# A change to a kernel

A Trainium2 kernel in raw Bass. Each change is traced through the code before it is run; then its result is given, and at the end why.

## The inputs

From the reference program:

~~~python
kernel_name = 'mk_decoder_preln_d4_seqx_r8_9ecb3f'
~~~

The reference program's inputs, by name, type and shape:

~~~text
x: float32 [32, 128, 128]
ctx_768: float32 [32, 120, 96]
mask_BxS2_bk0: bool [32, 120]
mask_BxS_bf1: bool [32, 128]
mask_BxS2_bf1: bool [32, 120]
L0_attn_in_proj: float32 [128, 64]
L0_attn_out_proj: float32 [64, 128]
L0_attn_frequencies: float32 [64]
L0_attn_decays: float32 [64]
L0_attn_ss_W: float32 [128, 128]
L0_attn_ss_b: float32 [128]
L0_attn_gate_W: float32 [128, 128]
L0_attn_gate_b: float32 [128]
L0_attn_fin_W: float32 [128, 128]
L0_attn_fin_b: float32 [128]
L0_xattn_Wq: float32 [128, 128]
L0_xattn_bq: float32 [128]
L0_xattn_Wk: float32 [96, 128]
L0_xattn_bk: float32 [128]
L0_xattn_Wv: float32 [96, 128]
L0_xattn_bv: float32 [128]
L0_xattn_Wo: float32 [128, 128]
L0_xattn_bo: float32 [128]
L0_xattn_ln_gamma: float32 [128]
L0_xattn_ln_beta: float32 [128]
L0_ffn_router_w: float32 [8, 128]
L0_ffn_w_gate: float32 [8, 128, 512]
L0_ffn_w_up: float32 [8, 128, 512]
L0_ffn_w_down: float32 [8, 512, 128]
L1_attn_Wproj: float32 [128, 384]
L1_attn_bproj: float32 [384]
L1_attn_W0: float32 [8, 8]
L1_attn_ln_g: float32 [8]
L1_attn_ln_b: float32 [8]
L1_attn_gn_g: float32 [128]
L1_attn_gn_b: float32 [128]
L1_attn_Wout: float32 [128, 128]
L1_attn_bout: float32 [128]
L1_xattn_ln_x_g: float32 [96]
L1_xattn_ln_x_b: float32 [96]
L1_xattn_ln_l_g: float32 [128]
L1_xattn_ln_l_b: float32 [128]
L1_xattn_qn_g: float32 [64]
L1_xattn_kn_g: float32 [64]
L1_xattn_Wq: float32 [128, 128]
L1_xattn_Wkv: float32 [256, 96]
L1_xattn_Wlkv: float32 [256, 128]
L1_xattn_Wo: float32 [128, 128]
L1_xattn_bo: float32 [128]
L1_ffn_gate_w: float32 [64, 128]
L1_ffn_gate_b: float32 [64]
L1_ffn_w1: float32 [64, 88, 128]
L1_ffn_w2: float32 [64, 128, 88]
L1_ffn_w3: float32 [64, 88, 128]
L1_ffn_ws1: float32 [176, 128]
L1_ffn_ws2: float32 [128, 176]
L1_ffn_ws3: float32 [176, 128]
L2_attn_W_qkv: float32 [384, 128]
L2_attn_W_out: float32 [128, 128]
L2_attn_b_out: float32 [128]
L2_xattn_Wq: float32 [128, 128]
L2_xattn_Wk: float32 [96, 128]
L2_xattn_Wv: float32 [96, 128]
L2_xattn_W_film_in: float32 [128, 256]
L2_xattn_b_film_in: float32 [256]
L2_xattn_W_film_out: float32 [128, 256]
L2_xattn_b_film_out: float32 [256]
L2_xattn_g_norm_in: float32 [128]
L2_xattn_b_norm_in: float32 [128]
L2_xattn_g_norm_out: float32 [128]
L2_xattn_b_norm_out: float32 [128]
L2_xattn_g_ffn: float32 [128]
L2_xattn_b_ffn: float32 [128]
L2_xattn_W1: float32 [128, 512]
L2_xattn_b1: float32 [512]
L2_xattn_W2: float32 [512, 128]
L2_xattn_b2: float32 [128]
L2_xattn_log_dt: float32 [128]
L2_xattn_A_re: float32 [128, 64]
L2_xattn_A_im: float32 [128, 64]
L2_xattn_C_re: float32 [128, 64]
L2_xattn_C_im: float32 [128, 64]
L2_xattn_D_skip: float32 [128]
L2_xattn_mod_gate: float32 []
L2_ffn_router_w: float32 [8, 128]
L2_ffn_actor_w1: float32 [50, 128]
L2_ffn_actor_b1: float32 [50]
L2_ffn_actor_w2: float32 [6, 50]
L2_ffn_actor_b2: float32 [6]
L2_ffn_gate_w: float32 [8, 336, 128]
L2_ffn_up_w: float32 [8, 336, 128]
L2_ffn_down_w: float32 [8, 128, 336]
L3_attn_gamma: float32 [128]
L3_attn_w_qkv: float32 [128, 3072]
L3_attn_w_out: float32 [1024, 128]
L3_xattn_q_w: float32 [128, 128]
L3_xattn_q_b: float32 [128]
L3_xattn_kv_w: float32 [96, 256]
L3_xattn_kv_b: float32 [256]
L3_xattn_proj_w: float32 [128, 128]
L3_xattn_proj_b: float32 [128]
L3_ffn_W_up: float32 [512, 128]
L3_ffn_W_down: float32 [128, 512]
L3_ffn_W_q: float32 [512, 128]
L3_ffn_keys: float32 [4, 64, 2, 64]
L3_ffn_down_embed: float32 [512, 128]
L3_ffn_up_embed: float32 [512, 128]
~~~

## The kernel

This version passes the check below. Parts that the changes do not touch are left out, as marked.

~~~python
from collections import namedtuple
from contextlib import ExitStack, contextmanager
import numpy as np
import concourse.bass as bass
from concourse import mybir
F32 = mybir.dt.float32
BF16 = mybir.dt.bfloat16
I32 = mybir.dt.int32
U8 = mybir.dt.uint8
U32 = mybir.dt.uint32
ALU = mybir.AluOpType
ACT = mybir.ActivationFunctionType
AX = mybir.AxisListType
NB, S, D = 32, 128, 128
SC, DC = 120, 96
P = 128
EPS = 1e-5
DMA = 16
def row(t, i):
    return t[:, bass.ds(i, 1), :].rearrange("p a n -> p (a n)")
# ... lines 21 to 25 left out
    def restart(self):
        self.eng.sem_clear(self.sem)
        self.n = 0
# ... lines 29 to 40 left out
        def sb(name, shape, dt=F32):
            return ctx.enter_context(nc.sbuf_tensor(f"{label}_{name}", shape, dt))
        def ps(name, shape, dt=F32):
            return ctx.enter_context(nc.psum_tensor(f"{label}_{name}", shape, dt))
# ... lines 45 to 49 left out
def norm_vector(R, dve, s):
    dve.tensor_scalar(R.vareps[:], R.stats[:, :, 1], EPS, None, ALU.add).then_inc(s.var_ready, 1)
    dve.wait_ge(s.rstd_ready, 1)
    dve.scalar_tensor_tensor(out=R.shift[:], in0=R.stats[:, :, 0], scalar=-1.0, in1=R.rstd[:],
                             op0=ALU.mult, op1=ALU.mult).then_inc(s.shift_ready, 1)
    dve.wait_ge(s.shift_ready, 1)
# ... lines 56 to 58 left out
def normalised(R, dve, i, out):
    return dve.tensor_scalar(out, row(R.x, i), R.rstd[:, bass.ds(i, 1)], R.shift[:, bass.ds(i, 1)],
                             ALU.mult, ALU.add)
# ... lines 62 to 76 left out
        last = dve.bn_stats(R.bn[:, r], row(R.x, i * 2 + r))
    chain(last)
    for r in range(2):
        last = dve.bn_aggr(R.aggr[:, r], R.bn[:, r])
    chain(last)
    return dve.tensor_copy(pair(R.stats, i), R.aggr[:, 0:2])
PHASES, LAYOUTS = [], []
def transposed(a, n, *axes):
    return np.ascontiguousarray(np.transpose(a[n], axes or None))
# ... lines 86 to 89 left out
def load(sp, A, sem, pairs):
    for tile, name in pairs:
        sp.dma_start(tile[:], A[name]).then_inc(sem, DMA)
U = 2
def held(i, n=U):
# ... lines 95 to 97 left out
PER = 4
def skewed(eng, depth, n=NB, per=PER):
# ... lines 100 to 131 left out
def after(eng, sem, count):
    if not isinstance(count, int) or count > 0:
        eng.wait_ge(sem, count)
class Steps(Chain):
    def mark(self, ins):
        self.n += 1
        ins.then_inc(self.sem, 1)
        return self.n
    def need(self, n):
        self.eng.wait_ge(self.sem, n)
# ... lines 142 to 144 left out
    for part in TWO_PI:
        chain(dve.scalar_tensor_tensor(out=arg, in0=n, scalar=-part, in1=arg, op0=ALU.mult, op1=ALU.add))
    chain(dve.tensor_scalar(arg, arg, 3.1415925, -3.1415925, ALU.min, ALU.max))
def flip_vector(R, dve, s, T):
    E = T.router.shape[1]
# ... lines 150 to 157 left out
def flip_tensor(R, pe, s, T):
    E = T.router.shape[1]
# ... lines 160 to 170 left out
def flip_scalar(R, act, s, T):
    with act.Fori(0, NB // 4 // U) as i:
        for u, b, n in held(i):
            act.wait_ge(s.xT_psum, n)
            act.activation(T.xT[:, u], T.p_t[:, u], ACT.Copy)
            act.activation(row(T.xTall[:].rearrange("p (g r) t -> p g (r t)", r=4), b), T.p_t[:, u], ACT.Copy).then_inc(s.xT_ready, 1)
FLIP = "var_ready rstd_ready shift_ready vchain w_in xhat_ready xT_psum xT_ready logits_psum logits_ready "
def flip_buffers(sb, ps, router, p_t, p_r):
    T = Named()
    T.router = router
    T.xhat = sb("f_xhat", [P, U, 4, P])
    T.xTall = sb("f_xTall", [P, NB, P])
    T.xT, T.logits = sb("f_xT", [P, U, 4 * P]), sb("f_logits", [P, NB, router.shape[1]])
    T.p_t, T.p_r = p_t, p_r
    return T
def all_row_stats(R, dve, chain):
# ... lines 187 to 195 left out
EXPERTS = "wexp_in0 wexp_in1 gate_psum up_psum silu_ready h_ready+2 down_psum out_added+2 "
G, NG = 4, NB // 4
def experts_buffers(sb, ps, E, FC, FP, names, cw):
    NW = min(E, 2)
    X = Named()
    X.E = E
    X.FC = FC
    X.FP = FP
    X.names = names
    X.cw = cw
    X.NW = NW
    X.wg = sb("wg", [P, NW, FC * FP])
    X.wu = sb("wu", [P, NW, FC * FP])
    X.wd = sb("wd", [FP, NW, FC * P])
    X.sg = sb("sg", [FP, 2, G * P])
    X.h = sb("h", [FP, 2, FC, G * P])
    X.table = sb("table", [FP, 1])
    X.p_g = ps("p_g", [P, 2, 512])
    X.p_u = ps("p_u", [P, 2, 512])
    X.p_o = ps("p_o", [P, 2, 512])
    X.landed = 3 * DMA
    return X
def experts_sync(sp, A, s, X):
    def expert(e, w):
# ... lines 220 to 229 left out
def experts_tensor(R, pe, s, X, T):
# ... lines 231 to 253 left out
def experts_scalar(R, act, s, X):
    act.activation(X.table[:], R.ones[0:X.FP, 0:1], ACT.Silu)
    with act.Fori(0, X.E * NG // 2) as g:
        for k in range(2 * X.FC):
            act.wait_ge(s.gate_psum, g * (2 * X.FC) + (k + 1))
            act.wait_ge(s.h_ready, g * (2 * X.FC) + (k + 1))
            act.activation(X.sg[:, k % 2], X.p_g[0:X.FP, k % 2], ACT.Silu).then_inc(s.silu_ready, 1)
def experts_vector(R, dve, s, X):
# ... lines 262 to 280 left out
def l0_attn(nc, R, A):
    NS, GROUP = 64, 32
    kernel_rows = nc.dram_tensor("kernel_rows", (P, 2 * S), F32, kind="Internal").ap()
    with phase(nc, "l0_attn", SSM + "var_ready rstd_ready shift_ready w_in vchain decay_ready phase_ready trig_ready envelope_ready "
# ... lines 285 to 292 left out
        arg, turns, env, coef = sb("arg", [NS, S]), sb("turns", [NS, S]), sb("env", [NS, S]), sb("coef", [NS, P])
        kpad, toep = sb("kpad", [P, 2 * S]), sb("toep", [P, P, S])
        xall, y = sb("xall", [P, NB, D]), sb("y", [P, NB, D])
        work = sb("work", [P, 7 * U * 256])
        xhat, yrow, xyT, gates, prod = (work[:, a * U * 256:(a + n) * U * 256].rearrange("p (u c) -> p u c", u=U)
                                        for a, n in ((0, 1), (1, 1), (2, 2), (4, 2), (6, 1)))
        xhat, yrow = (t.rearrange("p u (r c) -> p u r c", r=2) for t in (xhat, yrow))
        M = ssm_buffers(sb, work)
        skips = sb("skips", [P, COARSE])
        p_conv = ps("p_conv", [P, 2, GROUP, 32])
        p_t, p_g = ps("p_t", [P, U, 512]), ps("p_g", [P, U, 512])
        p_o = p_conv[:].rearrange("p g j b -> p (g j b)").rearrange("p (k c) -> p k c", c=512)[:, 0:U]
        toeplitz = bass.AP(kernel_rows.tensor, 0, [[1, P], [2 * S, P], [1, S]])
        with nc.Block() as block:
            @block.sync
            def _(sp):
                load(sp, A, s.w_in, [(freq, "L0_attn_frequencies"), (decay, "L0_attn_decays"), (times, "c_times"),
# ... lines 310 to 312 left out
                ssm_sync(sp, A, s, M)
                sp.wait_ge(s.padded, 1)
                sp.dma_start(kernel_rows, kpad[:]).then_inc(s.kernel_out, DMA)
                sp.wait_ge(s.kernel_out, DMA)
                sp.dma_start(toep[:], toeplitz).then_inc(s.toeplitz_in, DMA)
                sp.wait_ge(s.ssm_padded, COARSE)
                sp.dma_start(R.ssm_rows, M.kpad[:]).then_inc(s.rows_out, DMA)
                sp.wait_ge(s.rows_out, DMA)
            @block.gpsimd
            def _(pool):
                norm_pool(R, pool, s)
                pool.wait_ge(s.conv_copied, 4)
                with pool.Fori(0, NB // 2 // U) as i:
                    for u, b, n in held(i):
                        pool.wait_ge(s.xhat_ready, n)
                        pool.tensor_copy(yrow[:, u], pair(y, b)).then_inc(s.y_ready, 1)
            @block.vector
            def _(dve):
# ... lines 331 to 342 left out
                norm_vector(R, dve, s)
                chain(dve.memset(kpad[:, S:2 * S], 0.0))
                dve.wait_ge(s.kernel_psum, 1)
                dve.tensor_copy(kpad[:, 0:S], p_t[:, 0, 0:S]).then_inc(s.padded, 1)
                with dve.Fori(0, NB) as i:
                    normalised(R, dve, i, row(xall, i)).then_inc(s.all_normal, 1)
                ssm_tables(dve, chain, s, M)
                chain(dve.memset(skips[:], 0.0))
                chain(dve.tensor_copy(skips[:, 0:1], M.skip[:]))
                with dve.Fori(0, NB // 2 // U) as i:
                    chain.restart()
                    for u, b, n in held(i):
                        pair_normalised(R, dve, b, xhat[:, u]).then_inc(s.xhat_ready, 1)
                    for u, b, n in held(i):
                        dve.wait_ge(s.gelu_ready, n)
                        dve.tensor_tensor(prod[:, u], gates[:, u, 0:256], gates[:, u, 256:512], ALU.mult).then_inc(s.prod_ready, 1)
                        chain(dve.tensor_tensor(pair(R.x, b), pair(R.x, b), finb[:].unsqueeze(1).broadcast_to((P, 2, P)), ALU.add))
                    ssm_lags(dve, chain, M, i)
                    dve.tensor_tensor(M.kpad[:, S - 1:S], M.kpad[:, S - 1:S], skips[:, bass.ds(i, 1)], ALU.add).then_inc(s.ssm_padded, 1)
                    for u, b, n in held(i):
                        dve.wait_ge(s.out_psum, n)
                        chain(dve.tensor_tensor(pair(R.x, b), pair(R.x, b), side(p_o[:, u, 0:256]), ALU.add))
                        chain(pair_stats(R, dve, b, chain))
            @block.scalar
            def _(act):
                act.wait_ge(s.w_in, 11 * DMA)
                act.activation(rate[:, 1:2], decay[:], ACT.Exp).then_inc(s.decay_ready, 1)
                act.wait_ge(s.envelope_ready, 1)
                act.activation(env[:], env[:], ACT.Exp).then_inc(s.trig_ready, 1)
                act.wait_ge(s.phase_ready, 1)
                act.activation(arg[:], arg[:], ACT.Sin, scale=0.5).then_inc(s.trig_ready, 1)
# ... lines 374 to 388 left out
            def _(pe):
# ... lines 390 to 401 left out
                with pe.Fori(0, NB // 2 // U) as i:
# ... lines 403 to 409 left out
                    for u, b, n in held(i):
                        pe.wait_ge(s.xyT_ready, n)
                        pe.matmul(p_g[:, u, 0:256], gateW[:], xyT[:, u, 0:256], start=True, stop=True)
                        pe.matmul(p_g[:, u, 256:512], ssW[:], xyT[:, u, 256:512], start=True, stop=True).then_inc(s.gates_psum, 1)
                    for u, b, n in held(i):
# ... lines 415 to 417 left out
                        mm.then_inc(s.out_psum, 1)
PHASES.append(l0_attn)
LAYOUTS.append(lambda a: {
    "L0_attn_frequencies": column(a, "L0_attn_frequencies"), "L0_attn_decays": column(a, "L0_attn_decays"),
    "c_times": np.ascontiguousarray(np.broadcast_to(np.arange(S - 1, -1, -1, dtype=np.float32), (64, S))),
    "L0_attn_in_proj": transposed(a, "L0_attn_in_proj"), "L0_attn_out_proj": a["L0_attn_out_proj"],
# ... lines 424 to 435 stand in the diff
        xhat, xT, cT = sb("xhat", [P, 2, P]), sb("xT", [P, 2, P]), sb("cT", [DC + 1, 2, SC])
        qp, qpo, qn, qT, sq = sb("qp", [P, 2, P]), sb("qpo", [P, PER, P]), sb("qn", [P, 2, P]), sb("qT", [P, 2, P]), sb("sq", [P, P])
        kTm, va, ksq = sb("kTm", [P, PER, SUB, SC]), sb("va", [P, PER, H, 32]), sb("ksq", [P, P])
        sums, norms, powers, kscale = sb("sums", [P, PER, 2]), sb("norms", [P, PER, 2]), sb("powers", [P, PER, 2]), sb("kscale", [P, PER])
# ... lines 440 to 445 stand in the diff
            def _(sp):
                load(sp, A, s.w_in, [(wq, "L0_xattn_Wq"), (wo, "L0_xattn_Wo"), (bq, "L0_xattn_bq"), (bo, "L0_xattn_bo"),
                                     (gam, "L0_xattn_ln_gamma"), (bet, "L0_xattn_ln_beta"), (head4, "c_head4")])
# ... lines 449 to 459 stand in the diff
                    for b, u in item(0):
                        after(pool, s.kT_psum, b - 1)
                        pool.tensor_copy(cT[:, u % 2], row(R.ctxT, b)).then_inc(s.ctx_ready, 1)
                    for b, u in item(4):
                        pool.tensor_tensor(xb[:, u % 2], row(R.x, b), bet[:], ALU.add).then_inc(s.xb_ready, 1)
                    for b, u in item(1):
# ... lines 466 to 468 left out
                        pool.tensor_tensor(qpo[:, u], qp[:, u % 2], bo[:], ALU.add).then_inc(s.qpo_ready, 1)
# ... lines 470 to 559 left out
            def _(pe):
                pe.wait_ge(s.w_in, 11 * DMA)
                for item in skewed(pe, 5):
# ... lines 563 to 598 left out
                    for b, u in item(4):
                        pe.matmul(p_c[:, 256:384], headsT[:, u % 2], wo[:], start=True, stop=True).then_inc(s.out_psum, 1)
                    for b, u in item(3):
                        pe.wait_ge(s.exp_ready, b * 2 + 2)
# ... lines 603 to 606 left out
                        mm.then_inc(s.av_psum, 1)
PHASES.append(l0_xattn)
LAYOUTS.append(lambda a: {
    **{n: a[n] for n in ("L0_xattn_Wq", "L0_xattn_Wk", "L0_xattn_Wv", "L0_xattn_Wo")},
# ... lines 611 to 670 stand in the diff
    PAIRS = NB // 2
    with phase(nc, "l1_attn", "var_ready rstd_ready shift_ready w_in blocks_ready composed vchain xhat_ready xT_psum xT_ready proj_psum proj_read "
                   "sq1_ready var1_ready std1_ready outer1_ready states1_psum part1_read z2_ready sq2_ready var2_ready std2_ready "
                   "outer2_ready states2_psum part2_read sums_ready mean_psum centred_ready sq3_ready squares_ready sqmean_psum gnvar_ready gnstd_ready "
                   "ctx_ready ctxT_psum ctxT_ready out_psum out_taken xb_ready") as (s, sb, ps):
# ... lines 676 to 679 left out
        xhat, xT = sb("xhat", [P, W]), sb("xT", [P, W])
# ... lines 681 to 687 left out
        p_s, p_t, p_c, p_o, p_m = ps("p_s", [P, 2, 2, 512]), ps("p_t", [P, 512]), ps("p_c", [P, 512]), ps("p_o", [P, 512]), ps("p_m", [P, 512])
# ... lines 689 to 691 left out
        def wide(t):
            return t.unsqueeze(2).broadcast_to((P, 2 * H, HD))
# ... lines 694 to 701 left out
            def _(sp):
                load(sp, A, s.w_in, [(wT, "L1_attn_Wkq_T"), (bqk, "L1_attn_bkq"), (wout, "L1_attn_Wout"), (bd, "L1_attn_W0"),
                                     (bdm, "c_blocks8"), (bout, "L1_attn_bout"), (upper, "c_upper"),
                                     (g, "L1_attn_ln_g"), (lnb, "L1_attn_ln_b"), (gng, "L1_attn_gn_g"), (gnb, "L1_attn_gn_b")])
                sp.dma_start(wproj[:, 0:3 * P], A["L1_attn_Wproj"]).then_inc(s.w_in, DMA)
                sp.dma_start(bproj[:, 0:3 * P], A["L1_attn_bproj"]).then_inc(s.w_in, DMA)
            @block.gpsimd
            def _(pool):
                norm_pool(R, pool, s)
                pool.wait_ge(s.composed, 2)
                for item in skewed(pool, 3, PAIRS):
                    for b, u in item(2):
                        after(pool, s.out_taken, b)
                        pool.tensor_tensor(side(xb[:]), pair(R.x, b), both(bout), ALU.add).then_inc(s.xb_ready, 1)
# ... lines 716 to 918 left out
def l1_xattn(nc, R, A, xb, ys, xTall):
    H, HD, K = 2, 64, P + SC
    N, TOP, CAP, FAR, CLEAR = 64, 6, 64, 8192, 4
    SLOTS, WIDE = N * CAP, D + 2
# ... lines 923 to 930 left out
        ctxt, m4, mneg, onesb = sb("ctxt", [SC, NB, DC]), sb("m4", [1, NB, SC // 4], U32), sb("mneg", [1, NB, SC], BF16), sb("onesb", [1, P], BF16)
        z, zc, st, bn = sb("z", [P, 2, P]), sb("zc", [SC, 2, DC]), sb("st", [SC, PER, 4]), sb("bn6", [SC, PER, 6])
# ... lines 933 to 937 left out
        nm, nb, E, eT = sb("nm", [P, H]), sb("nb", [P, H]), sb("E", [P, H, K]), sb("eT", [P, 4, P])
        rden, heads, headsT = sb("rden", [P, H]), sb("heads", [P, P]), sb("headsT", [P, P])
        router, gb, lower, far = sb("router", [P, N]), sb("gb", [P, N]), sb("lower", [P, P]), sb("far", [P, N])
        lowerb, onesP = sb("lowerb", [P, P], BF16), sb("onesP", [P, P], BF16)
        empty, zero = sb("empty", [P, SLOTS // P // CLEAR, WIDE]), sb("zero", [P, 1024])
        slot, dest, x6 = sb("slot", [P, NB, 8], U32), sb("dest", [P, NB, TOP]), sb("x6", [P, PER, TOP, WIDE])
        hit, xh, xT = sb("hit", [P, TOP, N]), sb("xh", [P, 2, D]), sb("xT", [P, P])
        lg, nl, ex, total, inv = sb("lg", [P, N]), sb("nl", [P, 1]), sb("ex", [P, N]), sb("total", [P, 1]), sb("inv", [P, 1])
        pr, biased, eight, picks = sb("pr", [P, N]), sb("biased", [P, N]), sb("eight", [P, 8]), sb("picks", [P, 2, N], BF16)
        cum, tot, pos, left, value, first = (sb(n, [P, k]) for n, k in (("cum", 2 * N), ("tot", N), ("pos", N), ("left", N), ("value", N), ("first", 8)))
        p_t, p_q, p_k, p_n = ps("p_t", [P, 512]), ps("p_q", [P, 512]), ps("p_k", [P, 512]), ps("p_n", [P, 512])
# ... lines 949 to 1225 left out
SSM_N, LAGS, COARSE = 64, 16, S // 16
SSM_NAMES = ("log_dt", "D_skip", "A_re", "A_im", "C_re", "C_im")
def ssm_buffers(sb, work):
    M, NS, N = Named(), SSM_N, LAGS + COARSE
    spare = sb("ssm_spare", [P, 2 * N * NS])
    lagged = lambda t, k: t[:, k * N * NS:(k + 1) * N * NS].rearrange("p (l n) -> p l n", n=NS)
    M.logdt, M.skip, M.are, M.aim, M.cre, M.cim = (sb(f"ssm_{n}", [P, 1 if n in ("log_dt", "D_skip") else NS]) for n in SSM_NAMES)
    M.times, M.dt, M.quarter, M.kpad = sb("ssm_times", [P, N]), sb("ssm_dt", [P, 1]), sb("ssm_quarter", [P, 1]), sb("ssm_kpad", [P, 2 * S])
    M.re, M.im, M.er, M.ei, M.q, M.t1, M.t2 = (sb(f"ssm_t_{n}", [P, NS]) for n in ("re", "im", "er", "ei", "q", "t1", "t2"))
    M.wre, M.wim = sb("ssm_wre", [P, NS]), sb("ssm_wim", [P, NS])
    M.env, M.arg, M.turns, M.cosine = lagged(work, 0), lagged(work, 1), lagged(spare, 0), lagged(spare, 1)
    M.fine, M.coarse = sb("ssm_fine", [P, LAGS, 2, NS]), sb("ssm_coarse", [P, COARSE, 2, NS])
    M.terms, M.sums = spare[:, 0:LAGS * 2 * NS].rearrange("p (l n) -> p l n", l=LAGS), sb("ssm_sums", [P, LAGS])
# ... lines 1239 to 1242 left out
def ssm_tables(dve, chain, s, M):
    NS, N = SSM_N, LAGS + COARSE
# ... lines 1245 to 1281 left out
    chain(dve.scalar_tensor_tensor(out=wre[:], in0=er[:], scalar=2.0, in1=q[:], op0=ALU.mult, op1=ALU.mult))
    chain(dve.scalar_tensor_tensor(out=wim[:], in0=ei[:], scalar=2.0, in1=q[:], op0=ALU.mult, op1=ALU.mult))
# ... lines 1284 to 1296 left out
def ssm_lags(dve, chain, M, i):
    power = M.coarse[:, bass.ds(i, 1)].rearrange("p a c n -> p a (c n)").broadcast_to((P, LAGS, 2 * SSM_N))
    chain(dve.tensor_tensor(M.terms[:], M.fine[:].rearrange("p l c n -> p l (c n)"), power, ALU.mult))
    chain(dve.tensor_reduce(M.sums[:], M.terms[:], AX.X, ALU.add))
    chain(dve.tensor_copy(M.kpad[:, bass.ds(i * LAGS + (S - 1), LAGS)], M.sums[:]))
# ... lines 1302 to 1318 left out
    E, K, CAP = 64, 6, 64
    xb = nc.dram_tensor("slots_in", (E * CAP, D + 2), F32, kind="Internal").ap()
    ys = nc.dram_tensor("shares_out", (NB * P * K, D), F32, kind="Internal").ap()
# ... lines 1322 to 1327 left out
    E, CAP, FP, W, V = 64, 64, 88, 2, 4
    NP, TARGETS = E // 2, NB * P * 6
    with phase(nc, "l1_slots", "x0 x1 up0 up1 down0 down1 xT_psum+2 xT_ready meta_ready+2 hid_psum+2 silu_ready h_ready y_psum+2 y_ready+2") as (s, sb, ps):
        x, w13, w2 = sb("x", [P, W, D + 2]), sb("w13", [P, W, 4 * FP]), sb("w2", [FP, W, 2 * P])
        to, part = sb("to", [P, V, 1], U32), sb("part", [P, V, 1])
        xT, sg, h, y = sb("xT", [P, W, P]), sb("sg", [FP, W, P]), sb("h", [FP, W, P]), sb("y", [P, V, P])
        p_x, p_h, p_y = ps("p_x", [P, W, 512]), ps("p_h", [P, W, 512]), ps("p_y", [P, W, 512])
        x_in, up_in, down_in = [s.x0, s.x1], [s.up0, s.up1], [s.down0, s.down1]
# ... lines 1336 to 1413 left out
    K, V, FC, FP = 6, 4, 2, 88
    with phase(nc, "l1_combine", EXPERTS + "vchain got0 got1 got2 got3 got_added") as (s, sb, ps):
        X = experts_buffers(sb, ps, 1, FC, FP, ("L1_ffn_ws1", "L1_ffn_ws3", "L1_ffn_ws2"), None)
        T = Named()
        T.xTall = xTall
        got, total = sb("got", [P, V, 2, K * D]), sb("total", [P, 2, 2, D])
        got_in = [s.got0, s.got1, s.got2, s.got3]
        rows = ys.rearrange("(b p k) d -> p b (k d)", p=P, k=K)
        with nc.Block() as block:
            @block.sync
            def _(sp):
                experts_sync(sp, A, s, X)
                for n in range(NB // 2):
                    after(sp, s.got_added, n + 1 - V)
                    sp.dma_start(got[:, n % V], rows[:, n * 2:n * 2 + 2]).then_inc(got_in[n % V], DMA)
            @block.scalar
            def _(act):
                experts_scalar(R, act, s, X)
            @block.tensor
            def _(pe):
                experts_tensor(R, pe, s, X, T)
# ... lines 1435 to 1477 left out
        xhat, xT = sb("xhat", [P, U, 2, P]), sb("xT", [P, U, 256])
        k, v, qT = sb("k", [P, U, 2, P]), sb("v", [P, U, 2, P]), sb("qT", [P, U, 256])
        memT, memW, z = sb("memT", [P, U, 2, P]), sb("memW", [P, U, 2, P + 1]), sb("z", [P, U, 2, 2])
        p_t, p_kv, p_m, p_o = (ps(n, [P, U, 512]) for n in ("p_t", "p_kv", "p_m", "p_o"))
        M = P + 1
        with nc.Block() as block:
            @block.sync
            def _(sp):
                load(sp, A, s.w_in, [(wqkv, "L2_attn_W_qkv"), (wout, "L2_attn_W_out"), (bout, "L2_attn_b_out")])
            @block.gpsimd
            def _(pool):
                norm_pool(R, pool, s)
# ... lines 1490 to 1569 left out
        def sb(name, shape):
            return ctx.enter_context(nc.sbuf_tensor(f"xattn_{name}", shape, F32))
        toep, xin, film = sb("toep", [P, P, S]), sb("xin", [P, NB, D]), sb("film", [P, NB, 2 * D])
        M = Named()
        M.w1, M.w2, M.b1, M.gf, M.bff = sb("w1", [P, 512]), sb("w2", [P, 4, P]), sb("b1", [P, 4]), sb("gf", [P, 1]), sb("bff", [P, 1])
        M.b2, M.go, M.bo = sb("b2", [1, P]), sb("go", [P, P]), sb("bo", [P, P])
# ... lines 1576 to 1583 left out
        gam, bet, part = sb("gam", [P, P]), sb("bet", [P, P]), sb("part", [P, P])
# ... lines 1585 to 1588 left out
        xhat, xT, cT = sb("xhat", [P, PER, P]), sb("xT", [P, P]), sb("cT", [DC, 2, SC])
        kq, V = sb("kq", [P, SC + P]), sb("V", [SC, PER, P])
# ... lines 1591 to 1911 left out
def l2_ffn(nc, R, A):
    E, AH, K = 8, 50, 6
    with phase(nc, "l2_ffn", FLIP + EXPERTS + "max_ready exps_ready ah_psum ah_ready+2 al_psum+2 al_ready+2") as (s, sb, ps):
# ... lines 1915 to 1919 left out
        T = flip_buffers(sb, ps, router, p_t=X.p_g, p_r=X.p_u)
        with nc.Block() as block:
            @block.sync
            def _(sp):
                load(sp, A, s.w_in, [(router, "L2_ffn_router_w"), (w1, "L2_ffn_actor_w1"), (w2, "L2_ffn_actor_w2"),
                                     (b1, "L2_ffn_actor_b1"), (b2, "L2_ffn_actor_b2"), (order, "c_order6")])
                experts_sync(sp, A, s, X)
            @block.gpsimd
            def _(pool):
                norm_pool(R, pool, s)
# ... lines 1930 to 2007 left out
def l3_attn(nc, R, A):
    HD, NH, HALF = 64, 16, 8
# ... lines 2010 to 2022 left out
            def _(sp):
                load(sp, A, s.w_in, [(wqkv, "L3_attn_w_qkv"), (wout, "L3_attn_w_out"), (gam, "L3_attn_gamma")])
            @block.gpsimd
            def _(pool):
                norm_pool(R, pool, s)
                pool.wait_ge(s.squares_ready, 1)
                pool.tensor_tensor(ssq[:], ssq[:], R.minus_half[:], ALU.pow).then_inc(s.rms_ready, 1)
# ... lines 2030 to 2163 left out
def l3_xattn(nc, R, A):
    H, HD, SUB = 16, 8, 4
# ... lines 2166 to 2178 left out
            def _(sp):
                load(sp, A, s.w_in, [(wq, "L3_xattn_q_w"), (wo, "L3_xattn_proj_w"), (bq, "L3_xattn_q_b"), (bo, "L3_xattn_proj_b"),
                                     (head4, "c_head4"), (slot4, "c_slot4")])
                sp.dma_start(wkv[0:DC], A["L3_xattn_kv_w"]).then_inc(s.w_in, DMA)
                sp.dma_start(wkv[DC:DC + 1], A["L3_xattn_kv_b"]).then_inc(s.w_in, DMA)
# ... lines 2184 to 2316 left out
def l3_ffn(nc, R, A):
    H, NK, K, NE, HF = 4, 64, 8, 512, 4
    NG_, NC = H * NE, H * 2 * K * K
    W, PAIRS, PER2 = 2 * P, NB // 2, 2
    with phase(nc, "l3_ffn", "var_ready rstd_ready shift_ready w_in vchain xhat_ready xT_psum xT_ready q_psum q_ready sim_psum sums_ready cut_ready exp_ready "
# ... lines 2322 to 2324 left out
        xhat, xT, qT = sb("xhat", [P, W]), sb("xT", [P, PER2, W]), sb("qT", [P, HF, W])
        top, first, m, xs = sb("top", [P, 2, 2 * H, K]), sb("first", [P, 2 * H]), sb("m", [P, 2 * H]), sb("xs", [P, 2 * H, 2 * K])
        sums, cand = sb("sums", [P, PER2, 2, NG_]), sb("cand", [P, PER2, 2 * H, 2 * K * K])
        cut, fit, z = sb("cut", [P, PER2, 2 * H, K]), sb("fit", [P, 2 * H, K * K]), sb("z", [P, 2 * H])
# ... lines 2329 to 2332 left out
        p_w, p_x = ps("p_w", [P, 512]), ps("p_x", [P, 2, W])
        with nc.Block() as block:
            @block.sync
            def _(sp):
                load(sp, A, s.w_in, [(wq, "L3_ffn_W_q"), (keys, "L3_ffn_keys"), (down, "L3_ffn_down_embed"), (up, "L3_ffn_up_embed"),
                                     (wup, "L3_ffn_W_up"), (wdn, "L3_ffn_W_down")])
            @block.gpsimd
            def _(pool):
                norm_pool(R, pool, s)
# ... lines 2342 to 2398 left out
            def _(act):
# ... lines 2400 to 2407 left out
                for item in skewed(act, 3, PAIRS, PER2):
# ... lines 2409 to 2413 left out
                    for b, u in item(0):
                        for r in range(2):
                            last = act.activation(xhat[:, r * P:(r + 1) * P], row(R.x, b * 2 + r), ACT.Identity,
                                                  scale=R.rstd[:, bass.ds(b * 2 + r, 1)], bias=R.shift[:, bass.ds(b * 2 + r, 1)])
# ... lines 2418 to 2504 left out
def decoder(nc, A, out):
    with ExitStack() as ctx:
        def sb(name, shape, dt=F32):
            return ctx.enter_context(nc.sbuf_tensor(name, shape, dt))
# ... lines 2509 to 2518 left out
        R.ones = sb("ones", [P, P])
        R.ctxT = sb("ctxT", [DC + 1, NB, SC])
        R.causal = sb("causal", [P, P])
        R.head8 = sb("head8", [P, 16])
# ... lines 2523 to 2528 stand in the diff
                @block.sync
                def _(sp):
                    sp.dma_start(R.x[:], A["x"]).then_inc(s.x_in, DMA)
                    sp.dma_start(R.ctxT[0:DC], A["ctx_768"]).then_inc(s.consts_in, DMA)
                    sp.dma_start(R.ident[:], A["c_ident"]).then_inc(s.consts_in, DMA)
# ... lines 2534 to 2537 left out
                def _(pool):
                    pool.memset(R.ones[:], 1.0)
                    pool.memset(R.minus_half[:], -0.5).then_inc(s.fills_done, 1)
                @block.vector
                def _(dve):
                    dve.memset(R.ctxT[DC:DC + 1], 1.0)
                    dve.wait_ge(s.x_in, DMA)
                    all_row_stats(R, dve, Chain(dve, s.vchain))
# ... lines 2546 to 2550 left out
                def _(sp):
                    sp.dma_start(out, R.x[:]).then_inc(s.stored, DMA)
                    sp.wait_ge(s.stored, DMA)
# ... lines 2554 to 2564 left out
def kernel(**inputs):
# ... lines 2566 to 2570 left out
    A = {n: nc.dram_tensor(f"in_{n}", a.shape, mybir.dt.from_np(a.dtype), kind="ExternalInput").ap()
# ... lines 2572 to 2576 left out
~~~

## The check

Each version is built for the chip and then run in the instruction-level simulator with its race detector on. The run must end, and the outputs must be finite and agree with the reference within bounds. A version can fail by a data race, a semaphore race, a deadlock, NaN or inf, wrong values, a read of memory that it has not written, or a refusal by the build. The simulator fills memory that was never written with NaN and refuses most reads of bytes that still belong to an earlier tile. The race detector takes semaphore waits and drains, with what follows from them, as order. Queue order serves between TensorE's matmuls and transposes, except in the row-tile case below; on another engine it does not order a compute instruction's write after an earlier compute instruction's read, whatever the distance. It also counts as data races, when nothing orders them, two engines on one PSUM bank and 32-partition quadrant, reads included; two matmuls from different row tiles of one tiling mode into one bank and quadrant; and two Pool instructions in which different Q7 cores both read or both write the same 16 partitions, the cores being counted from each operand's start partition. A wait on an engine's compute instruction covers its earlier compute instructions. Most reads of SBUF or PSUM bytes last written under another tensor's name are refused, padding included.

## Change 1, to the kernel above

~~~diff
--- before.py
+++ after.py
@@ -424,12 +424,13 @@
     "L0_attn_ss_W": transposed(a, "L0_attn_ss_W"), "L0_attn_gate_W": transposed(a, "L0_attn_gate_W"),
     "L0_attn_fin_W": transposed(a, "L0_attn_fin_W"), "L0_attn_fin_b": repeated(a, "L0_attn_fin_b"),
     "L0_attn_ss_b": column(a, "L0_attn_ss_b"), "L0_attn_gate_b": column(a, "L0_attn_gate_b")})
+BLOCKS0, CLEAR0, TILES0 = 264, 8, 72
 def l0_xattn(nc, R, A):
     H, HD, SUB = 16, 8, 4
     SCALE = HD ** -0.5
     with phase(nc, "l0_xattn", "var_ready rstd_ready shift_ready w_in ones_set vchain pchain xhat_ready ctx_ready xT_psum xT_ready "
                    "kv_psum kT_psum q_psum q_taken kT_ready va_ready squares_q squares_k powers_ready qn_ready qnT_psum qT_ready scores_psum "
-                   "exp_ready av_psum heads_ready headsT_psum headsT_ready out_psum out_taken qpo_ready xb_ready lnvar_ready lnrstd_ready oT_ready rows_psum "
+                   "exp_ready av_psum heads_ready headsT_psum headsT_ready out_psum out_taken qpo_ready xb_ready lnvar_ready lnrstd_ready oT_ready rows_psum empty_ready cleared "
                    ) as (s, sb, ps):
         wq, wo, wkv = sb("wq", [P, P]), sb("wo", [P, P]), sb("wkv", [DC + 1, 256])
         bq, bo, gam, bet, head4 = sb("bq", [P, P]), sb("bo", [P, P]), sb("gam", [P, P]), sb("bet", [P, P]), sb("head4", [P, SUB])
@@ -440,6 +441,7 @@
         E, oT = sb("E", [P, 2, 4, SUB * P]), sb("oT", [P, SUB, P])
         rden, heads, headsT = sb("rden", [P, H]), sb("heads", [P, 2, P]), sb("headsT", [P, 2, P])
         z, xb, ln, bn, eps = sb("z", [P, 2, P]), sb("xb", [P, 2, P]), sb("ln", [P, 2, 4]), sb("bn6", [P, 6]), sb("eps", [P, 1])
+        empty = sb("empty", [P, BLOCKS0 // CLEAR0, D + 2])
         p_s, p_a, p_c, p_av, p_r = ps("p_s", [P, 4, SUB * P]), ps("p_a", [P, 512]), ps("p_c", [P, 512]), ps("p_av", [P, SUB, P]), ps("p_r", [P, SUB, P])
         with nc.Block() as block:
             @block.sync
@@ -449,11 +451,18 @@
                 for n, c in (("k", 0), ("v", P)):
                     sp.dma_start(wkv[0:DC, c:c + P], A[f"L0_xattn_W{n}"]).then_inc(s.w_in, DMA)
                     sp.dma_start(wkv[DC:DC + 1, c:c + P], A[f"L0_xattn_b{n}"]).then_inc(s.w_in, DMA)
+                sp.wait_ge(s.empty_ready, 2)
+                rows = BLOCKS0 // CLEAR0
+                for c in range(CLEAR0):
+                    sp.dma_start(R.slots0.rearrange("(p a) d -> p a d", p=P)[:, c * rows:(c + 1) * rows], empty[:]).then_inc(s.cleared, DMA)
+                sp.wait_ge(s.cleared, CLEAR0 * DMA)
             @block.gpsimd
             def _(pool):
                 chain = Chain(pool, s.pchain)
                 chain(pool.memset(eps[:], EPS))
                 norm_pool(R, pool, s)
+                pool.memset(empty[:, :, 0:D], 0.0).then_inc(s.empty_ready, 1)
+                pool.memset(empty[:, :, D:D + 2], 65536.0).then_inc(s.empty_ready, 1)
                 pool.wait_ge(s.w_in, 11 * DMA)
                 for item in skewed(pool, 5):
                     chain.restart()
@@ -611,60 +620,237 @@
     "c_head4": (np.arange(P)[:, None] // 8 % 4 == np.arange(4)[None, :]).astype(np.float32),
     **{n: a[n].reshape(1, -1) for n in ("L0_xattn_bk", "L0_xattn_bv")},
     **{n: repeated(a, n) for n in ("L0_xattn_bq", "L0_xattn_bo", "L0_xattn_ln_gamma", "L0_xattn_ln_beta")}})
-def l0_ffn(nc, R, A):
-    E = 8
-    with phase(nc, "l0_ffn", FLIP + EXPERTS + "max_ready exps_ready") as (s, sb, ps):
-        router = sb("router", [P, E])
-        m1, m2, cw, tmp = sb("m1", [P, NB]), sb("m2", [P, NB]), sb("cw", [P, NB, E]), sb("tmp", [P, NB, E])
-        X = experts_buffers(sb, ps, E, 4, P, ("L0_ffn_w_gate", "L0_ffn_w_up", "L0_ffn_w_down"), cw)
-        T = flip_buffers(sb, ps, router, p_t=X.p_g, p_r=X.p_u)
+def l0_route(nc, R, A, tab):
+    E, REGION = 8, NB * P
+    with phase(nc, "l0_route", "var_ready rstd_ready shift_ready w_in vchain xhat_ready xT_psum xT_ready logits_psum top_ready picks_ready "
+                   "pair_ready cum_psum cum_taken slot_ready") as (s, sb, ps):
+        router, base, first = sb("router", [P, E]), sb("base", [P, E]), sb("first", [P, E])
+        lower, lowerb, onesb, dest = sb("lower", [P, P]), sb("lowerb", [P, P], BF16), sb("onesb", [P, P], BF16), sb("dest", [P, NB, 2])
+        steps, order, upto = sb("steps", [P, NB]), sb("order", [P, TILES0]), sb("upto", [P, E, E])
+        xh, xT, x2 = sb("xh", [P, 2, P]), sb("xT", [P, P]), sb("x2", [P, PER, 2, D + 2])
+        lg, eight, pk, pb = sb("lg", [P, E]), sb("eight", [P, 2, 8]), sb("pk", [P, 2, 2, E]), sb("pb", [P, 2, E], BF16)
+        d, den, pos, at, atf, slot = sb("d", [P, 2, 1]), sb("den", [P, 1]), sb("pos", [P, E]), sb("at", [P, 2, E]), sb("atf", [P, 2]), sb("slot", [P, NB, 2], U32)
+        held_, fit, tiles, low, ends = sb("held", [P, E]), sb("fit", [P, E, NB]), sb("tiles", [P, E]), sb("low", [P, E, E]), sb("ends", [P, E])
+        past, which, gone = sb("past", [P, TILES0, E]), sb("which", [P, TILES0]), sb("gone", [P, TILES0])
+        p_a, p_b = ps("p_a", [P, 512]), ps("p_b", [P, 512])
         with nc.Block() as block:
             @block.sync
             def _(sp):
-                load(sp, A, s.w_in, [(router, "L0_ffn_router_w")])
-                experts_sync(sp, A, s, X)
+                load(sp, A, s.w_in, [(router, "L0_ffn_router_w"), (lower, "c_before"), (dest, "c_dest2"), (first, "c_first"),
+                                     (steps, "c_steps"), (order, "c_order"), (upto, "c_upto")])
             @block.gpsimd
             def _(pool):
                 norm_pool(R, pool, s)
+                last = pool.to_reg(BLOCKS0 * P - 1)
+                for b in range(NB):
+                    pool.wait_ge(s.slot_ready, b + 1)
+                    for k in range(2):
+                        pool.indirect_dma_start(R.slots0, bass.IndirectOffsetOnAxis(ap=slot[:, b, k:k + 1], axis=0), x2[:, b % PER, k], None,
+                                                bounds_check=last, oob_is_err=False).then_inc(R.sent0[b % PER], DMA)
+                for u in range(PER):
+                    pool.wait_ge(R.sent0[u], NB // PER * 2 * DMA)
+            @block.vector
+            def _(dve):
+                chain = Steps(dve, s.vchain)
+                norm_vector(R, dve, s)
+                chain(dve.memset(onesb[:], 1.0))
+                dve.wait_ge(s.w_in, 7 * DMA)
+                chain(dve.tensor_copy(lowerb[:], lower[:]))
+                chain(dve.tensor_copy(base[:], first[:]))
+                for item in skewed(dve, 6):
+                    chain.restart()
+                    for b, u in item(0):
+                        normalised(R, dve, b, xh[:, u % 2]).then_inc(s.xhat_ready, 1)
+                    for b, u in item(2):
+                        dve.wait_ge(s.cum_psum, b + 1)
+                        chain(dve.tensor_tensor(pos[:], p_b[:, 0:E], base[:], ALU.add))
+                        dve.tensor_tensor(base[:], base[:], p_b[:, E:2 * E], ALU.add).then_inc(s.cum_taken, 1)
+                        chain(dve.tensor_tensor(at[:], pk[:, u % 2], pos[:].unsqueeze(1).broadcast_to((P, 2, E)), ALU.mult))
+                        chain(dve.tensor_reduce(atf[:], at[:], AX.X, ALU.add))
+                        dve.tensor_copy(row(slot, b), atf[:])
+                        dve.wait_ge(s.pair_ready, b + 1)
+                        chain(dve.tensor_scalar(den[:], d[:, u % 2], 1.0, None, ALU.add))
+                        chain(dve.reciprocal(x2[:, u, 0, D + 1:D + 2], den[:]))
+                        dve.tensor_tensor(x2[:, u, 1, D + 1:D + 2], d[:, u % 2], x2[:, u, 0, D + 1:D + 2], ALU.mult).then_inc(s.slot_ready, 1)
+                    for b, u in item(1):
+                        dve.wait_ge(s.logits_psum, b + 1)
+                        chain(dve.tensor_copy(lg[:], p_b[:, 2 * E:3 * E]))
+                        dve.max(eight[:, u % 2], lg[:]).then_inc(s.top_ready, 1)
+                        dve.wait_ge(s.top_ready, b + 1)
+                        chain(dve.tensor_tensor(pk[:, u % 2], lg[:].unsqueeze(1).broadcast_to((P, 2, E)),
+                                                eight[:, u % 2, 0:2].unsqueeze(2).broadcast_to((P, 2, E)), ALU.is_equal))
+                        dve.tensor_tensor(pb[:, u % 2], pk[:, u % 2, 0], pk[:, u % 2, 1], ALU.add).then_inc(s.picks_ready, 1)
+                chain.restart()
+                chain(dve.tensor_tensor(held_[:], base[:], first[:], ALU.subtract))
+                chain(dve.tensor_tensor(fit[:], steps[:].unsqueeze(1).broadcast_to((P, E, NB)), held_[:].unsqueeze(2).broadcast_to((P, E, NB)), ALU.is_lt))
+                chain(dve.tensor_reduce(tiles[:], fit[:], AX.X, ALU.add))
+                chain(dve.tensor_tensor(low[:], upto[:], tiles[:].unsqueeze(1).broadcast_to((P, E, E)), ALU.mult))
+                chain(dve.tensor_reduce(ends[:], low[:], AX.X, ALU.add))
+                chain(dve.tensor_tensor(past[:], order[:].unsqueeze(2).broadcast_to((P, TILES0, E)),
+                                        ends[:].unsqueeze(1).broadcast_to((P, TILES0, E)), ALU.is_ge))
+                chain(dve.tensor_reduce(which[:], past[:], AX.X, ALU.add))
+                chain(dve.tensor_tensor(past[:], past[:], tiles[:].unsqueeze(1).broadcast_to((P, TILES0, E)), ALU.mult))
+                chain(dve.tensor_reduce(gone[:], past[:], AX.X, ALU.add))
+                chain(dve.tensor_tensor(gone[:], order[:], gone[:], ALU.subtract))
+                chain(dve.scalar_tensor_tensor(out=gone[:], in0=which[:], scalar=float(NB), in1=gone[:], op0=ALU.mult, op1=ALU.add))
+                dve.tensor_scalar(tab[:, 0], gone[:], float(E * NB), None, ALU.min)
+                dve.tensor_scalar(tab[:, 1], which[:], float(E - 1), None, ALU.min)
+            @block.scalar
+            def _(act):
+                act.wait_ge(s.w_in, 7 * DMA)
+                for item in skewed(act, 6):
+                    for b, u in item(1):
+                        act.wait_ge(s.xhat_ready, b + 1)
+                        after(act, R.sent0[u], (b - u) * (2 * DMA // PER))
+                        act.activation(x2[:, u, :, 0:D], xh[:, u % 2].unsqueeze(1).broadcast_to((P, 2, D)), ACT.Copy)
+                        act.activation(x2[:, u, :, D], row(dest, b), ACT.Copy)
+                    for b, u in item(0):
+                        act.wait_ge(s.xT_psum, b + 1)
+                        act.activation(xT[:], p_a[:, 0:P], ACT.Copy).then_inc(s.xT_ready, 1)
+                    for b, u in item(1):
+                        act.wait_ge(s.top_ready, b + 1)
+                        act.activation(d[:, u % 2], eight[:, u % 2, 0:1], ACT.Exp, scale=-1.0, bias=eight[:, u % 2, 1:2]).then_inc(s.pair_ready, 1)
+            @block.tensor
+            def _(pe):
+                pe.wait_ge(s.w_in, 7 * DMA)
+                for item in skewed(pe, 6):
+                    for b, u in item(2):
+                        pe.wait_ge(s.picks_ready, b + 1)
+                        pe.matmul(p_b[:, 0:E], lowerb[:], pb[:, u % 2], start=True, stop=True)
+                        pe.matmul(p_b[:, E:2 * E], onesb[:], pb[:, u % 2], start=True, stop=True).then_inc(s.cum_psum, 1)
+                    for b, u in item(0):
+                        pe.wait_ge(s.xhat_ready, b + 1)
+                        pe.transpose(p_a[:, 0:P], xh[:, u % 2], R.ident[:]).then_inc(s.xT_psum, 1)
+                        pe.wait_ge(s.xT_ready, b + 1)
+                        for old, _ in item(1):
+                            pe.wait_ge(s.picks_ready, old + 1)
+                        for old, _ in item(2):
+                            pe.wait_ge(s.cum_taken, old + 1)
+                        pe.matmul(p_b[:, 2 * E:3 * E], xT[:], router[:], start=True, stop=True).then_inc(s.logits_psum, 1)
+def l0_experts(nc, R, A, ys, tab):
+    E, F, V = 8, 4, 4
+    TARGETS = NB * P * 2
+    with phase(nc, "l0_experts", "x0 x1 x2 x3 w0 w1 w2 w3 xT_psum+4 xT_ready meta_ready+4 gate_psum up_psum silu_ready h_ready down_psum+4 y_ready") as (s, sb, ps):
+        x, w, to, part = sb("x", [P, V, D + 2]), sb("w", [P, V, 3 * F * P]), sb("to", [P, V, 1], U32), sb("part", [P, V, 1])
+        xT, sg, h, y, table = sb("xT", [P, 2, P]), sb("sg", [P, 2, F * P]), sb("h", [P, 2, F * P]), sb("y", [P, V, P]), sb("table", [P, 1])
+        p_x, p_g, p_u, p_y = ps("p_x", [P, 512]), ps("p_g", [P, 2, 512]), ps("p_u", [P, 2, 512]), ps("p_y", [P, 512])
+        x_in, w_in = [s.x0, s.x1, s.x2, s.x3], [s.w0, s.w1, s.w2, s.w3]
+        blocks = R.slots0.rearrange("(n p) d -> n p d", p=P)
+        with nc.Block() as block:
+            @block.sync
+            def _(sp):
+                with sp.Fori(0, TILES0 // V) as i:
+                    for u in range(V):
+                        j = i * V + u
+                        source = sp.value_load(tab[0:1, 0, bass.ds(j, 1)], min_val=0, max_val=E * NB)
+                        expert = sp.value_load(tab[0:1, 1, bass.ds(j, 1)], min_val=0, max_val=E - 1)
+                        sp.wait_ge(s.xT_psum, j + 1)
+                        sp.wait_ge(s.meta_ready, j + 1)
+                        sp.dma_start(x[:, u], blocks[bass.ds(source, 1)].rearrange("a p d -> p (a d)")).then_inc(x_in[u], DMA)
+                        sp.wait_ge(s.down_psum, j + 1)
+                        sp.dma_start(w[:, u], A["L0_ffn_w"][bass.ds(expert, 1)].rearrange("a p n -> p (a n)")).then_inc(w_in[u], DMA)
+            @block.gpsimd
+            def _(pool):
+                last = pool.to_reg(TARGETS - 1)
+                for j in range(TILES0):
+                    pool.wait_ge(s.y_ready, j + 1)
+                    pool.indirect_dma_start(ys, bass.IndirectOffsetOnAxis(ap=to[:, j % V], axis=0), y[:, j % V], None,
+                                            bounds_check=last, oob_is_err=False).then_inc(R.stored0[j % V], DMA)
+                for v in range(V):
+                    pool.wait_ge(R.stored0[v], TILES0 // V * DMA)
+            @block.vector
+            def _(dve):
+                for item in skewed(dve, 6, TILES0):
+                    for b, u in item(0):
+                        dve.wait_ge(x_in[u], (b - u) * (DMA // V) + DMA)
+                        after(dve, R.stored0[u], (b - u) * (DMA // V))
+                        dve.tensor_copy(part[:, u], x[:, u, D + 1:D + 2])
+                        dve.tensor_copy(to[:, u], x[:, u, D:D + 1]).then_inc(s.meta_ready, 1)
+                    for b, u in item(1):
+                        dve.wait_ge(s.up_psum, b + 1)
+                        dve.wait_ge(s.silu_ready, b + 1)
+                        dve.tensor_tensor(h[:, u % 2], sg[:, u % 2], p_u[:, u % 2], ALU.mult).then_inc(s.h_ready, 1)
+            @block.scalar
+            def _(act):
+                act.activation(table[:], R.ones[:, 0:1], ACT.Silu)
+                for item in skewed(act, 6, TILES0):
+                    for b, u in item(0):
+                        act.wait_ge(s.xT_psum, b + (V + 1))
+                        act.activation(xT[:, u % 2], p_x[:, 0:P], ACT.Copy).then_inc(s.xT_ready, 1)
+                    for b, u in item(1):
+                        act.wait_ge(s.gate_psum, b + 1)
+                        act.activation(sg[:, u % 2], p_g[:, u % 2], ACT.Silu).then_inc(s.silu_ready, 1)
+                    for b, u in item(2):
+                        act.wait_ge(s.down_psum, b + (V + 1))
+                        act.wait_ge(s.meta_ready, b + (V + 1))
+                        act.activation(y[:, u], p_y[:, 0:P], ACT.Copy, scale=part[:, u]).then_inc(s.y_ready, 1)
+            @block.tensor
+            def _(pe):
+                for item in skewed(pe, 6, TILES0):
+                    for b, u in item(0):
+                        pe.wait_ge(x_in[u], (b - u) * (DMA // V) + DMA)
+                        pe.transpose(p_x[:, 0:P], x[:, u, 0:D], R.ident[:]).then_inc(s.xT_psum, 1)
+                    for b, u in item(1):
+                        pe.wait_ge(s.xT_ready, b + 1)
+                        pe.wait_ge(w_in[u], (b - u) * (DMA // V) + DMA)
+                        for f in range(F):
+                            mm = pe.matmul(p_g[:, u % 2, f * P:(f + 1) * P], w[:, u, f * P:(f + 1) * P], xT[:, u % 2], start=True, stop=True)
+                        mm.then_inc(s.gate_psum, 1)
+                        for f in range(F):
+                            mm = pe.matmul(p_u[:, u % 2, f * P:(f + 1) * P], w[:, u, (F + f) * P:(F + f + 1) * P], xT[:, u % 2], start=True, stop=True)
+                        mm.then_inc(s.up_psum, 1)
+                    for b, u in item(2):
+                        pe.wait_ge(s.h_ready, b + 1)
+                        after(pe, s.y_ready, b)
+                        for f in range(F):
+                            mm = pe.matmul(p_y[:, 0:P], h[:, u % 2, f * P:(f + 1) * P], w[:, u, (2 * F + f) * P:(2 * F + f + 1) * P],
+                                           start=(f == 0), stop=(f == F - 1))
+                        mm.then_inc(s.down_psum, 1)
+def l0_combine(nc, R, A, ys):
+    K, V = 2, 4
+    with phase(nc, "l0_combine", "vchain got0 got1 got2 got3 got_added") as (s, sb, ps):
+        got, total = sb("got", [P, V, G, K * D]), sb("total", [P, G, D])
+        got_in = [s.got0, s.got1, s.got2, s.got3]
+        rows = ys.rearrange("(b p k) d -> p b (k d)", p=P, k=K)
+        with nc.Block() as block:
+            @block.sync
+            def _(sp):
+                for n in range(NG):
+                    after(sp, s.got_added, n + 1 - V)
+                    sp.dma_start(got[:, n % V], rows[:, n * G:(n + 1) * G]).then_inc(got_in[n % V], DMA)
             @block.vector
             def _(dve):
                 chain = Chain(dve, s.vchain)
-                norm_vector(R, dve, s)
-                flip_vector(R, dve, s, T)
-                dve.wait_ge(s.logits_ready, NB // 4)
-                wide = lambda t: t[:].unsqueeze(2).broadcast_to((P, NB, E))
-                L = T.logits
-                chain(dve.tensor_reduce(m1[:], L[:], AX.X, ALU.max))
-                chain(dve.tensor_tensor(cw[:], L[:], wide(m1), ALU.is_equal))
-                chain(dve.scalar_tensor_tensor(out=cw[:], in0=cw[:], scalar=-3e38, in1=L[:], op0=ALU.mult, op1=ALU.add))
-                chain(dve.tensor_reduce(m2[:], cw[:], AX.X, ALU.max))
-                dve.tensor_tensor(tmp[:], L[:], wide(m1), ALU.subtract).then_inc(s.max_ready, 1)
-                chain(dve.tensor_tensor(cw[:], L[:], wide(m2), ALU.is_ge))
-                dve.wait_ge(s.exps_ready, 1)
-                chain(dve.tensor_tensor(cw[:], cw[:], tmp[:], ALU.mult))
-                chain(dve.tensor_reduce(m1[:], cw[:], AX.X, ALU.add))
-                chain(dve.reciprocal(m2[:], m1[:]))
-                chain(dve.tensor_tensor(cw[:], cw[:], wide(m2), ALU.mult))
-                experts_vector(R, dve, s, X)
-                dve.wait_ge(s.out_added, E * NG + 2)
-                all_row_stats(R, dve, chain)
-            @block.scalar
-            def _(act):
-                flip_scalar(R, act, s, T)
-                act.wait_ge(s.max_ready, 1)
-                act.activation(tmp[:], tmp[:], ACT.Exp).then_inc(s.exps_ready, 1)
-                experts_scalar(R, act, s, X)
-            @block.tensor
-            def _(pe):
-                pe.wait_ge(s.w_in, DMA)
-                flip_tensor(R, pe, s, T)
-                pe.wait_ge(s.xT_ready, NB // 4)
-                pe.wait_ge(s.logits_ready, NB // 4)
-                experts_tensor(R, pe, s, X, T)
+                for n in range(NG):
+                    dve.wait_ge(got_in[n % V], (n // V + 1) * DMA)
+                    dve.tensor_tensor(total[:], got[:, n % V, :, 0:D], got[:, n % V, :, D:2 * D], ALU.add).then_inc(s.got_added, 1)
+                    dve.wait_ge(s.got_added, n + 1)
+                    chain(dve.tensor_tensor(R.x[:, n * G:(n + 1) * G], R.x[:, n * G:(n + 1) * G], total[:], ALU.add))
+                    for q in range(G):
+                        last = dve.bn_stats(R.bn[:, q], R.x[:, n * G + q])
+                    chain(last)
+                    for q in range(G):
+                        last = dve.bn_aggr(R.aggr[:, q], R.bn[:, q])
+                    chain(last)
+                    dve.tensor_copy(R.stats[:, n * G:(n + 1) * G], R.aggr[:, 0:G])
+def l0_ffn(nc, R, A):
+    ys = nc.dram_tensor("shares0_out", (NB * P * 2, D), F32, kind="Internal").ap()
+    with ExitStack() as ctx:
+        tab = ctx.enter_context(nc.sbuf_tensor("l0_tab", [P, 2, TILES0], U32))
+        l0_route(nc, R, A, tab)
+        l0_experts(nc, R, A, ys, tab)
+        l0_combine(nc, R, A, ys)
 PHASES.append(l0_ffn)
-LAYOUTS.append(lambda a: {
-    "L0_ffn_router_w": transposed(a, "L0_ffn_router_w"), "L0_ffn_w_gate": a["L0_ffn_w_gate"], "L0_ffn_w_up": a["L0_ffn_w_up"],
-    "L0_ffn_w_down": np.ascontiguousarray(a["L0_ffn_w_down"].reshape(8, 4, P, P).transpose(0, 2, 1, 3).reshape(8, P, 512))})
+def layout_l0_ffn(a):
+    spread = lambda v: np.ascontiguousarray(np.broadcast_to(np.asarray(v, np.float32), (P, *np.shape(v))))
+    down = a["L0_ffn_w_down"].reshape(8, 4, P, P).transpose(0, 2, 1, 3).reshape(8, P, 512)
+    return {
+        "L0_ffn_router_w": transposed(a, "L0_ffn_router_w"),
+        "L0_ffn_w": np.ascontiguousarray(np.concatenate([a["L0_ffn_w_gate"], a["L0_ffn_w_up"], down], 2)),
+        "c_dest2": ((np.arange(NB)[None, :, None] * P + np.arange(P)[:, None, None]) * 2 + np.arange(2)[None, None, :]).astype(np.float32),
+        "c_first": spread(np.arange(8) * NB * P), "c_steps": spread(np.arange(NB) * P), "c_order": spread(np.arange(TILES0)),
+        "c_upto": spread(np.tril(np.ones((8, 8))))}
+LAYOUTS.append(layout_l0_ffn)
 def l1_attn(nc, R, A):
     H, HD = 16, 8
     W = 2 * P
@@ -2523,6 +2709,9 @@
         R.cap = sb("cap", [P, P])
         R.ssm_rows = nc.dram_tensor("ssm_rows", (P, 2 * S), F32, kind="Internal").ap()
         R.scattered = [ctx.enter_context(nc.semaphore(f"scattered{u}")) for u in range(PER)]
+        R.slots0 = nc.dram_tensor("slots0_in", (BLOCKS0 * P, D + 2), F32, kind="Internal").ap()
+        R.sent0 = [ctx.enter_context(nc.semaphore(f"sent0_{u}")) for u in range(4)]
+        R.stored0 = [ctx.enter_context(nc.semaphore(f"stored0_{u}")) for u in range(4)]
         R.stored = [ctx.enter_context(nc.semaphore(f"stored{u}")) for u in range(4)]
         with phase(nc, "load", "x_in consts_in fills_done row_done vchain") as (s, _, _):
             with nc.Block() as block:
~~~

### Trace

1. Hunks in order.
- Constants: `BLOCKS0, CLEAR0, TILES0 = 264, 8, 72`.
- l0_xattn: semaphores `empty_ready`, `cleared`; buffer `empty` [128, 33, 130] fp32; two Pool memsets; eight DMAs from SP that clear `R.slots0`.
- l0_ffn split in three. `l0_route` uses `xh` (2 slots), `xT`, `x2` (4 slots), `p_a`, `p_b`, `tab`. `l0_experts` uses `x`, `w`, `to`, `part`, `y` (4 slots), `xT`, `sg`, `h` (2 slots), `p_x`, `p_y` (one bank each), `p_g`, `p_u` (two each). `l0_combine` uses `got`, `total`, `R.x`, `R.stats`.
- Layout: merged weight `L0_ffn_w` and the tables `c_dest2`, `c_first`, `c_steps`, `c_order`, `c_upto`.
- decoder: DRAM `slots0_in`, semaphores `sent0_*`, `stored0_*`.

2. Clearing. The memsets cover columns 0 to 127 and 128 to 129 of `empty`, each incrementing `empty_ready`; SP waits for 2. Eight DMAs of 33 rows per partition cover 264 rows, and 264·128 is the whole DRAM tensor. SP waits `CLEAR0 * DMA` = 128. So every slot row has an owner before the scatter, and the target 65536 exceeds `TARGETS - 1` = 8191, so empty rows are dropped. The l0_xattn SBUF total cannot be formed from the printed lines.

3. Meaning of `skewed`. Its body is left out. In printed use, depth 5 goes with `item(0)` to `item(4)`, and depth 3 with `item(0)` to `item(2)`, so stage k at trip t handles b = t−k, with u = b mod 4. Depth 6 with three stages leaves later stages empty.

4. `p_b` in l0_route. PE trip t writes cum(t−2) after `picks_ready` t−1, which follows the DVE read of logits(t−2). DVE reads cum after `cum_psum`, then reads logits(t−1). PE writes logits(t) only after `picks_ready` t and `cum_taken` t−1. At t=0 and t=1 the waits that do not apply are empty items; at t=33 cum(31) waits for `picks_ready` 32. Does any read overlap a write in this bank? The `for old, _ in item(1)` and `item(2)` waits close both directions. `p_a` is closed by `pe.wait_ge(s.xT_ready, b + 1)` in the same trip.

5. Who reads `xh`, and does DVE wait for them? The writer is `normalised(R, dve, b, xh[:, u % 2])`, with no wait in front of it. The readers are the PE transpose and `act.activation(x2[:, u, :, 0:D], xh[:, u % 2]...)`, which stands in ACT's `item(1)`.
Take b=4. ACT's copy runs in ACT trip 5, after `after(act, R.sent0[u], (b - u) * (2 * DMA // PER))`, that is `sent0[0]` ≥ 32, two scatter DMAs. DVE overwrites slot 0 with b=6 at the start of DVE trip 6.
DVE's waits by then: in trip 5, `item(2)` with b=3 waits `cum_psum` 4 and `pair_ready` 4; `item(1)` with b=4 waits `logits_psum` 5 and its own `top_ready` 5.
`pair_ready` 4 is ACT's Exp of b=3, at the end of ACT trip 4. `logits_psum` 5 needs `xT_ready` 5, ACT's `item(0)` of trip 4, b=4. Both precede ACT trip 5.

6. Does anything indirect cover that copy? `cum_psum` 4 needs `picks_ready` 4, from DVE itself. `slot_ready` goes to Pool, and Pool's DMAs raise `sent0`, for which DVE never waits. `chain.restart()` clears a semaphore used by DVE alone. So ACT's read of `xh[:, 0]` for b=4 and DVE's write for b=6 are unordered. The same holds from b=0 against b=2. The transpose reader is covered by `logits_psum`. This is a write after an unordered read across engines.

7. `eight` and `d` for comparison. DVE writes `eight` for b in trip b+1; the earlier reader is Exp of b−2, covered by `pair_ready` b−1 waited in DVE's `item(2)` of trip b. It is ordered. `d` for b is written after `top_ready` b+1, after DVE's reads of d(b−2). `x2` slots are held by `sent0`: use b=4 needs 32, two increments of 16, and the arithmetic agrees.

8. Table arithmetic. `tiles` counts multiples of 128 below the expert's count; `ends` is an inclusive running sum; the block is `which * 32 + order - gone`, capped at 256, a cleared block below 264. 8192 rows need at most 64+8 = 72 tiles. Values close.

9. l0_experts, loads. `xT_psum`, `meta_ready` and `down_psum` are printed with `+4`, which the existing `h_ready+2` waits show to be an initial count. SP's wait j+1 then means tile j−4 is done, so `x` and `w` slots are safe. `x_in[u]` at b=5 waits (5−1)·4+16 = 32, the second load. `to`, `part` and `y` are held by `stored0` through `meta_ready`. No cycle appears: down(j−4) is issued in PE trip j−2, before x of j is needed.

10. `p_x`, one bank. PE `item(0)` writes it after waiting only `x_in[u]`. ACT reads it in `act.activation(xT[:, u % 2], p_x[:, 0:P], ACT.Copy)`. Does the transpose of b=1 wait for ACT's read of b=0? PE trip 0 has no `item(1)` work. PE trip 1 begins with `item(0)`, b=1, and the wait `xT_ready` ≥ 1 stands after it in `item(1)`. In a middle trip, b=20: PE's last waits are `xT_ready` 19 (b=18), `h_ready` 18 and `y_ready` 17; ACT's copy of b=19 is covered by none. With four `x` slots, the load behind `x_in` of the next tile waits for `xT_psum`, `meta_ready` and `down_psum` counts of tiles at least four earlier, so it gives no order either.
The transpose and the ACT read fall in one bank and all quadrants, and the Trainium skill's PSUM page calls that a hardware collision, with nothing stalling either engine.

11. Other places, briefly. `p_y` waits `after(pe, s.y_ready, b)`, which closes it. l0_combine waits `got_in` per slot and SP holds slots by `got_added`. `R.bn` and `R.aggr` are indexed up to 3; their shapes are in left-out lines. The phase uses 1+2+2+1 = 6 banks, within eight.

12. Weighing. Nothing printed points to a build refusal, a deadlock or a wrong count. Two unordered pairs stand: `xh` in l0_route, met first, where DVE rewrites the slot ACT may still be copying; and `p_x` in l0_experts, where the next transpose may overwrite the bank ACT reads. Neither depends on timing for the detector, since no wait orders them on any schedule. The doubt lies in the unseen `skewed`. The forecast is a data race.

Verdict before the run: it fails with a data race (chance of passing: 6 in 100).

### Result

The version failed with a data race.

~~~text
RaceCondition: Single-core race (core 0)
WRITE(l0_route_xh) without proper synchronization with prior op READ(l0_route_xh) which is Activation instruction #336, but this WRITE is only synchronized with Activation instructions through #335.
Prior Instruction I-3225 : ACT Activation wait:S[l0_route_xhat_ready]>=1 out=[dt.float32@l0_route_x2_set:[[1040, 128], [130, 2], [1, 128]]] in=[dt.float32@l0_route_xh_set:[[256, 128], [0, 2], [1, 128]], 0, 1, 0] func=ActivationFunctionType.Copy 
Current Instruction I-2808 : DVE TensorScalarPtr out=[dt.float32@l0_route_xh_set:[[256, 128], [1, 128]]] in=[dt.float32@x_set+256:[[4096, 128], [1, 128]], dt.float32@rstd_set+2:[[32, 128], [1, 1]], dt.float32@shift_set+2:[[32, 128], [1, 1]]] op0=AluOpType.mult reverse0=False op1=AluOpType.add reverse1=False apply_transpose=False is_tensor_scalar_addr=False is_scalar_tensor_tensor=False is_tensor_tensor_scan=False negate_second_output=False  update:S[l0_route_xhat_ready]++1
~~~

## Trying a fix

Step 5 found it: DVE I-2808 normalises row 2 (`x_set+256`) into `xh` slot 0; ACT I-3225, row 0's Copy (#336), may still read it, since DVE is synchronized only through #335. Step 10's unordered `p_x` pair is the same slip and is mended too.

~~~diff
--- before.py
+++ after.py
@@ -661,4 +661,5 @@
                     chain.restart()
                     for b, u in item(0):
+                        after(dve, s.xT_ready, b)
                         normalised(R, dve, b, xh[:, u % 2]).then_inc(s.xhat_ready, 1)
                     for b, u in item(2):
@@ -790,4 +791,5 @@
                     for b, u in item(0):
                         pe.wait_ge(x_in[u], (b - u) * (DMA // V) + DMA)
+                        after(pe, s.xT_ready, b)
                         pe.transpose(p_x[:, 0:P], x[:, u, 0:D], R.ident[:]).then_inc(s.xT_psum, 1)
                     for b, u in item(1):
~~~

With `xT_ready` at b, ACT has copied tile b-1 out of PSUM, and in its queue the `x2` copy of tile b-2 stands before that. In `l0_experts` the same count frees `p_x`. Both waits need only earlier trips, so no cycle appears, and later increments follow the waits. The left-out `skewed` likely orders the trips as traced. A fault in the unrun later phases, or a wrong value from an unseen table, remains the main risk. Chance of passing: 82 in 100.

The patched version passed the check.

The run shows that the version with both waits passes, so the check reports nothing beyond the two pairs mended; it was the simulator, not a chip. The patch cures the fault: DVE waits for a later ACT copy before it rewrites `xh`. It asks for slightly more than the `xh` pair needs: DVE no longer normalises tile b before ACT has emptied `p_a` of tile b-1. The wait in PE rests on the very read of `p_x` that the transpose must follow. The `p_x` wait was not run alone.

## Why change 1 failed

Deciding rule, from the check: a write needs a wait or a drain, or what follows from one, behind another engine's earlier read. The Trainium skill's architecture page calls unsynced concurrent access to the same memory a real hazard. These lines are new with the change, so no earlier wait had protected them. From b=4 on, ACT can stall on `sent0` before its copy while DVE goes on to overwrite the slot, so on a chip the copy could read the later tile's row (not run).

The trace in hindsight. The forecast was right. Steps 5 and 6 decided it, and step 6's "The same holds from b=0 against b=2" is the reported pair.

Step 3 inferred `skewed` from its use; the message's pair of rows 0 and 2 fits that reading. Step 9's `+4` as an initial count rests on a left-out parser. The message does not name the clearing, table and load counts; the patched version leaves those lines as they were, and its pass supports them.

The second fault, the `p_x` bank in step 10, is not named by the message (not run on its own). In the patched version PE waits at b=20 for `xT_ready` 20, ACT's copy of b=19, before the transpose.

To carry over. When a skewed loop reuses a buffer or a PSUM bank, list every reader engine and check that a wait or a drain, or what follows from one, puts each reader's last access before the overwrite. A consumer that runs one stage later is easily left out of the producer's chain of waits.
